# A change to a kernel

A Trainium2 kernel in Tile for eight cores. Each change is traced through the code before it is run; then its result is given, and at the end why.

## The inputs

From the reference program:

~~~python
kernel_name = 'mk_flamingo_gated_d1_seqx_r2_960585'
~~~

The reference program's inputs, by name, type and shape, before any split over the cores:

~~~text
x: bfloat16 [8, 512, 1024]
ctx_2048: bfloat16 [8, 512, 1024]
g_xattn: bfloat16 [1]
g_ffn: bfloat16 [1]
L0_xattn_ssm_kernel: bfloat16 [64, 1024]
L0_xattn_D: bfloat16 [64]
L0_ffn_G: bfloat16 [1024, 8]
L0_ffn_gate_w: bfloat16 [8, 128, 1024]
L0_ffn_up_w: bfloat16 [8, 128, 1024]
L0_ffn_down_w: bfloat16 [8, 1024, 128]
L0_ffn_lora_A: bfloat16 [8, 16, 1024]
L0_ffn_lora_B: bfloat16 [8, 1024, 16]
~~~

## The kernel

This version passes the check below.

~~~python
from concourse import bass, mybir
import concourse.tile as tile
from concourse.libnrt import (
    PhysicalAddress,
    TRN2_NUM_CORES_PER_NODE,
    get_dma_mask_from_physical,
    logical_to_physical_core_id,
)
BF = mybir.dt.bfloat16
F32 = mybir.dt.float32
ALU = mybir.AluOpType
ACTF = mybir.ActivationFunctionType
NB = 8
L = 1024
NK = 8
HC = 8
E = 8
GROUP = [list(range(8))]
def input_shard_spec():
    shard = ("core_a", "core_b", "hbm")
    return {
        "x": (None, shard, None),
        "ctx_2048": (None, shard, None),
        "L0_xattn_ssm_kernel": (shard, None),
        "L0_xattn_D": (shard,),
    }
def V(t, off, *dims):
    b = t[:]
    return bass.AP(b.tensor, b.offset + off, [b.ap[0], *[list(d) for d in dims]])
def D_(t, off, *dims):
    b = t[tuple(slice(None) for _ in t.shape)]
    return bass.AP(b.tensor, b.offset + off, [list(d) for d in dims])
NARM = 4 * TRN2_NUM_CORES_PER_NODE
def chip(arm):
    first = arm.logical - arm.logical % 8
    return [logical_to_physical_core_id(first + r, arm.node_id_4 & 1, trn_type="TRN2") for r in range(8)]
def to_root(arm):
    root = chip(arm)[0]
    me = arm.pa.phys
    return arm.logical % 8, root, get_dma_mask_from_physical(me, root)
def kernel(tc: tile.TileContext, ins: dict, outs: list) -> None:
    nc = tc.nc
    x, ctx = ins["x"], ins["ctx_2048"]
    ssm, Dv = ins["L0_xattn_ssm_kernel"], ins["L0_xattn_D"]
    out = outs[0]
    pid = nc.sync.partition_id()
    order = [2, 3, 4, 5, 6, 7, 0, 1]
    from contextlib import ExitStack
    with ExitStack() as st:
        const = st.enter_context(tc.sbuf_pool(name="const", bufs=1))
        xin = st.enter_context(tc.sbuf_pool(name="xin", bufs=1))
        tp_ = st.enter_context(tc.sbuf_pool(name="toep", bufs=1))
        rows = st.enter_context(tc.sbuf_pool(name="rows", bufs=2))
        scr = st.enter_context(tc.sbuf_pool(name="scr", bufs=3))
        kvp = st.enter_context(tc.sbuf_pool(name="kvp", bufs=2))
        small = st.enter_context(tc.sbuf_pool(name="small", bufs=3))
        ffn = st.enter_context(tc.sbuf_pool(name="ffn", bufs=2))
        x1p = st.enter_context(tc.sbuf_pool(name="x1p", bufs=3))
        rec = st.enter_context(tc.sbuf_pool(name="rec", bufs=1))
        ps_y = st.enter_context(tc.psum_pool(name="ps_y", bufs=2))
        ps_m = st.enter_context(tc.psum_pool(name="ps_m", bufs=2))
        ps_f = st.enter_context(tc.psum_pool(name="ps_f", bufs=4))
        ident = const.tile([128, 128], BF, name="ident")
        nc.gpsimd.memset(ident[:], 1.0)
        nc.gpsimd.affine_select(out=ident[:], in_=ident[:], pattern=[[-1, 128]], base=0,
                                channel_multiplier=1, compare_op=ALU.is_equal, fill=0.0)
        flip = const.tile([128, 128], BF, name="flip")
        nc.gpsimd.memset(flip[:], 1.0)
        nc.gpsimd.affine_select(out=flip[:], in_=flip[:], pattern=[[1, 128]], base=-127,
                                channel_multiplier=1, compare_op=ALU.is_equal, fill=0.0)
        ones = const.tile([128, 128], BF, name="ones")
        nc.gpsimd.memset(ones[:], 1.0 / L)
        cst = const.tile([128, 2], F32, name="cst")
        nhalf, euler = cst[:, 0:1], V(cst, 1, [0, E])
        nc.gpsimd.memset(nhalf, -0.5)
        nc.gpsimd.memset(cst[:, 1:2], 2.718281828459045)
        pieces = [(0, 0, L), (1, 0, L), (2, 0, 512), (2, 512, 512)] + [(3, c, 256) for c in range(0, L, 256)]
        in_sbuf = (2, 3)
        halved = [(3, 0), (3, 768)]
        nsem = len(pieces) + len(halved)
        lands = {}
        for i, (t, c0, w) in enumerate(pieces):
            if t in in_sbuf:
                land = rec.tile([128, 8, w], BF, name=f"land{i}")
                lands[t, c0] = i, land, land[:, 1:8, :]
            else:
                land = nc.dram_tensor(f"land{i}", [8, 8, 16, w], BF)
                lands[t, c0] = i, land, land[:, :, :, :]
        xt, ct, tt, S = {}, {}, {}, {}
        def spd(dma):
            if "sp" in S:
                tc.add_manual_dep(dma.ins, S["sp"].name, mybir.DependencyInfo(
                    mybir.DependencyClass.NoSync, mybir.DependencyReason.DATA), reason="load order")
            S["sp"] = dma.ins
        def load_rows(t, which="cx"):
            a, b = order[2 * t], order[2 * t + 1]
            for (src, d, nm) in ((ctx, ct, "ct"), (x, xt, "xt")):
                if nm[0] not in which:
                    continue
                tl = xin.tile([128, L], BF, name=f"{nm}{t}")
                if b == a + 1:
                    spd(nc.sync.dma_start(out=tl[:], in_=src[:, 8 * a:8 * a + 16, :].rearrange("b s l -> s b l")))
                else:
                    spd(nc.sync.dma_start(out=tl[0:64, :], in_=src[:, 8 * a:8 * a + 8, :].rearrange("b s l -> s b l")))
                    spd(nc.sync.dma_start(out=tl[64:128, :], in_=src[:, 8 * b:8 * b + 8, :].rearrange("b s l -> s b l")))
                d[t] = tl
        def load_toep(h):
            T = tp_.tile([128, L], BF, name=f"T{h}")
            if h == order[0]:
                nc.scalar.dma_start(out=T[:], in_=D_(ssm, h * L - 127, [1, 128], [1, L]))
            elif h == order[1]:
                spd(nc.sync.dma_start(out=T[:], in_=D_(ssm, h * L - 127, [1, 128], [1, L])))
            else:
                spd(nc.sync.dma_start(out=T[:], in_=D_(hpad, h * (L + 128) + 1, [1, 128], [1, L])))
            tt[h] = T
        hpad = nc.dram_tensor("hpad", [HC, 128 + L], BF)
        def pad_kernels():
            z = scr.tile([128, L], BF, name="scr")
            zero = const.tile([HC, 128], BF, name="zero")
            d8 = const.tile([HC, 1], BF, name="d8")
            nc.gpsimd.memset(zero[:], 0.0)
            nc.gpsimd.dma_start(out=z[0:HC, :], in_=ssm[:, :])
            nc.gpsimd.dma_start(out=d8[:], in_=D_(Dv, 0, [1, HC], [1, 1]))
            S["z"] = z, zero, d8
        def store_pad():
            z, zero, d8 = S["z"]
            nc.gpsimd.tensor_tensor(z[0:HC, 0:1], z[0:HC, 0:1], d8[:], ALU.add)
            nc.gpsimd.dma_start(out=hpad[:, 0:128], in_=zero[:])
            nc.gpsimd.dma_start(out=hpad[:, 128:], in_=z[0:HC, :])
        def fix_toep(h):
            T = tt[h]
            nc.gpsimd.affine_select(out=T[:, 0:128], in_=T[:, 0:128], pattern=[[1, 128]], base=-127,
                                    channel_multiplier=1, compare_op=ALU.is_ge, fill=0.0)
            return nc.vector.scalar_tensor_tensor(out=T[:, 0:128], in0=flip[:], scalar=Dbc[:, h:h + 1],
                                                  in1=T[:, 0:128], op0=ALU.mult, op1=ALU.add)
        gv = const.tile([128, 2], BF, name="gv")
        Dbc = const.tile([128, HC], BF, name="Dbc")
        tg = const.tile([128, 2], F32, name="tg")
        load_toep(order[0])
        nc.scalar.activation(tg[:, 0:1], nhalf, ACTF.Silu)
        def load_consts():
            pad_kernels()
            spd(nc.sync.dma_start(out=gv[:, 0:1], in_=D_(ins["g_xattn"], 0, [0, 128], [1, 1])))
            spd(nc.sync.dma_start(out=gv[:, 1:2], in_=D_(ins["g_ffn"], 0, [0, 128], [1, 1])))
        Wg = const.tile([128, NK, E * 128], BF, name="Wg")
        Wu = const.tile([128, NK, E * 128], BF, name="Wu")
        Wx = const.tile([128, NK, 144], BF, name="Wx")
        Wd = const.tile([128, E + 1, L], BF, name="Wd")
        lbn, lbT = (V(lands[3, 768][1], L * j, [128, 8], [1, 128]) for j in range(2))
        gw = ins["L0_ffn_gate_w"][:, :, :].rearrange("e f h -> (e f) h")
        uw = ins["L0_ffn_up_w"][:, :, :].rearrange("e f h -> (e f) h")
        la = ins["L0_ffn_lora_A"][:, :, :].rearrange("e r h -> (e r) h")
        def load_wx():
            spd(nc.sync.dma_start(out=Wx[:, :, 128:136], in_=ins["L0_ffn_G"][:, :].rearrange("(k p) e -> p k e", p=128)))
            spd(nc.sync.dma_start_transpose(out=Wx[:, :, 0:128], in_=la))
        def load_w(W, w, hf):
            spd(nc.sync.dma_start_transpose(out=W[:, :, hf * 512:hf * 512 + 512], in_=w[hf * 512:hf * 512 + 512, :]))
        def load_wd(hf):
            dw = ins["L0_ffn_down_w"][4 * hf:4 * hf + 4, :, :].rearrange("e h f -> (e h) f")
            b = Wd[:, 4 * hf:4 * hf + 4, :].rearrange("p e h -> p (e h)").unsqueeze(1)
            spd(nc.sync.dma_start_transpose(out=b, in_=dw))
        def load_lora_b():
            spd(nc.sync.dma_start(out=lbn, in_=ins["L0_ffn_lora_B"][:, :, :].rearrange("e (p q) r -> p e (q r)", p=128)))
        def prep_lora_b():
            lb2 = scr.tile([128, 8, 128], BF, name="scr")
            land = lands[3, 768][1]
            nc.gpsimd.tensor_copy(V(lb2, 0, [16, 8], [128, 8], [1, 16]), V(land, 0, [128, 8], [16, 8], [1, 16]))
            spd(nc.sync.dma_start_transpose(out=lbT, in_=lb2[:].rearrange("p q r -> p (q r)")))
        def place_lora_b():
            nc.scalar.copy(V(Wd, E * L, [8, 128], [1, 8]), V(lands[3, 768][1], L, [1, 128], [128, 8]))
        def load_xT(t):
            xT = xin.tile([128, NK, 128], BF, name=f"xT{t}")
            spd(nc.sync.dma_start_transpose(out=xT[:], in_=xt[t][:]))
            S["xT", t] = xT
        def wrap_k(t, h, eng, b0=0, b1=NK):
            kT = S["k", t]
            eng.tensor_copy(kT[:, h, b0:b1, 64:96], kT[:, h, b0:b1, 0:32])
        def k_rev(t):
            cr = S["cr", t] = scr.tile([128, L], BF, name="scr")
            nc.gpsimd.tensor_copy(V(cr, 0, [128, NK], [1, 128]), V(ct[t], 127, [128, NK], [-1, 128]))
        def k_rev0(h, b0, b1):
            if "cr0" not in S:
                S["cr0"] = scr.tile([128, L], BF, name="scr")
            o, i = (t[64 * h:64 * h + 64, :] for t in (S["cr0"], ct[0]))
            (nc.scalar.copy if h else nc.vector.tensor_copy)(
                bass.AP(o.tensor, o.offset + b0 * 128, [o.ap[0], [128, b1 - b0], [1, 128]]),
                bass.AP(i.tensor, i.offset + b0 * 128 + 127, [i.ap[0], [128, b1 - b0], [-1, 128]]))
        def k_T0(h, *cuts):
            if h == 0:
                S["k", 0] = rows.tile([128, 2, NK, 96], BF, name="kT")
            kT = S["k", 0]
            r = slice(64 * h, 64 * h + 64)
            ps = ps_m.tile([128, NK, 64], BF, name="m")
            for b0, b1 in cuts:
                for k in range(b0, b1):
                    nc.tensor.transpose(ps[:, k, :], S["cr0"][r, k * 128:(k + 1) * 128], ident[r, r])
                nc.scalar.copy(kT[:, h, b0:b1, 0:64], ps[:, b0:b1, :])
                if b1 < NK:
                    warm_pe(2)
        def k_T(t):
            kT = S["k", t] = rows.tile([128, 2, NK, 96], BF, name="kT")
            cr = S["cr", t]
            if t < 2:
                ps = ps_m.tile([128, NK, 128], BF, name="m")
                for k in range(NK):
                    nc.tensor.transpose(ps[:, k, :], cr[:, k * 128:(k + 1) * 128], ident[:])
                for h in range(2):
                    nc.scalar.copy(kT[:, h, :, 0:64], ps[:, :, h * 64:h * 64 + 64])
            else:
                for h in range(2):
                    spd(nc.sync.dma_start_transpose(out=kT[:, h, :, 0:64], in_=cr[h * 64:h * 64 + 64, :]))
        def k_wrap(t):
            for h in range(2):
                wrap_k(t, h, nc.gpsimd)
        def q_stats(t):
            xs = xt[t]
            stt = small.tile([128, 2, 6], F32, name="bst")
            mv = small.tile([128, 2], F32, name="mv")
            rs = small.tile([128, 1], F32, name="rs")
            for c in range(2):
                nc.vector.bn_stats(stt[:, c, :], xs[:, c * 512:(c + 1) * 512])
            nc.vector.bn_aggr(mv[:], stt[:])
            nc.gpsimd.tensor_scalar(rs[:], mv[:, 1:2], 1e-5, None, ALU.add)
            nc.gpsimd.tensor_tensor(rs[:], rs[:], nhalf, ALU.pow)
            nc.gpsimd.tensor_tensor(rs[:], rs[:], tg[:, 0:1], ALU.mult)
            S["st", t] = mv, rs
        def q_norm(t):
            mv, rs = S["st", t]
            qn = scr.tile([128, L], BF, name="scr")
            nc.vector.tensor_scalar(qn[:], xt[t][:], mv[:, 0:1], rs[:], ALU.subtract, ALU.mult)
            S["qn", t] = qn
        def q_T(t):
            qn = S["qn", t]
            qe = rows.tile([128, 2, NK, 128], BF, name="qe")
            if t < 2:
                ps2 = ps_m.tile([128, NK, 128], BF, name="m")
                for k in range(NK):
                    nc.tensor.transpose(ps2[:, k, :], qn[:, k * 128:(k + 1) * 128], ident[:])
            for h in range(2):
                if t < 2:
                    nc.scalar.copy(qe[:, h, :, 32:96], ps2[:, :, h * 64:h * 64 + 64])
                else:
                    spd(nc.sync.dma_start_transpose(out=qe[:, h, :, 32:96], in_=qn[h * 64:h * 64 + 64, :]))
            x1T = x1p.tile([128, NK, 128], BF, name="x1T")
            S["row", t] = qe, x1T
        def q_wrap(t):
            qe = S["row", t][0]
            for h in range(2):
                nc.gpsimd.tensor_copy(qe[:, h, :, 8:32], qe[:, h, :, 72:96])
                S["wrap", t] = nc.gpsimd.tensor_copy(qe[:, h, :, 96:128], qe[:, h, :, 32:64]).ins
        def kvm(i, b0=0, b1=NK):
            t, hh = divmod(i, 2)
            kT = S["k", t]
            if b0 == 0:
                S["kv", i] = kvp.tile([128, NK, 288], BF, name="kv")
            kv = S["kv", i]
            ko = hh * NK * 96 + b0 * 96
            n = b1 - b0
            nc.vector.tensor_tensor(V(kv, b0 * 288, [288, n], [64, 4], [1, 64]),
                                    V(kT, ko, [96, n], [0, 4], [1, 64]),
                                    V(kT, ko, [96, n], [8, 4], [1, 64]), ALU.mult)
            if b1 == NK:
                ko = hh * NK * 96
                nc.vector.tensor_tensor(V(kv, 256, [288, NK], [1, 32]),
                                        V(kT, ko, [96, NK], [1, 32]),
                                        V(kT, ko + 32, [96, NK], [1, 32]), ALU.mult)
        def conv(i, mid={}):
            T = tt[order[i]]
            kv = S["kv", i]
            ye = kvp.tile([128, NK, 4, 88], BF, name="ye")
            y4 = kvp.tile([128, NK, 32], BF, name="y4")
            for p in range(4):
                yb = ps_y.tile([128, 2, 256], F32, name="y")
                for d in range(2 * p + 2):
                    lhsT = T[:, d * 128:(d + 1) * 128]
                    if d <= 2 * p:
                        nc.tensor.matmul(yb[:], lhsT, kv[:, 2 * p - d:2 * p - d + 2, 0:256],
                                         start=d == 0, stop=False)
                    else:
                        nc.tensor.matmul(yb[:, 1, :], lhsT, kv[:, 0, 0:256], start=False, stop=True)
                nc.scalar.copy(V(ye, 2 * p * 352 + 24, [352, 2], [88, 4], [1, 64]),
                               V(yb, 0, [256, 2], [64, 4], [1, 64]))
                nc.scalar.copy(V(ye, 2 * p * 352 + 88, [352, 2], [88, 3], [1, 24]),
                               V(yb, 64 + 40, [256, 2], [64, 3], [1, 24]))
                if p in mid:
                    mid[p]()
            b4 = ps_m.tile([128, NK, 32], F32, name="m")
            for d in range(NK):
                nc.tensor.matmul(b4[:, d:NK, :], T[:, d * 128:(d + 1) * 128], kv[:, 0:NK - d, 256:288],
                                 start=d == 0, stop=d == NK - 1)
            nc.scalar.copy(y4[:], b4[:])
            S["y", i] = ye, y4
        def prod_y4(i, eng):
            t, hh = divmod(i, 2)
            qe = S["row", t][0]
            ye, y4 = S["y", i]
            Z = S["w", i] = kvp.tile([128, NK, 8, 64], BF, name="Z")
            eng.tensor_tensor(V(Z, 256, [512, NK], [32, 2], [1, 32]),
                              V(y4, 0, [32, NK], [0, 2], [1, 32]),
                              V(qe, hh * NK * 128 + 64, [128, NK], [32, 2], [1, 32]), ALU.mult)
        def prod_mul(i):
            t, hh = divmod(i, 2)
            qe = S["row", t][0]
            ye, y4 = S["y", i]
            qo = hh * NK * 128
            if ("w", i) not in S:
                prod_y4(i, nc.vector)
            Z = S["w", i]
            nc.vector.tensor_tensor(V(Z, 0, [512, NK], [64, 4], [1, 64]),
                                    V(ye, 24, [352, NK], [88, 4], [1, 64]),
                                    V(qe, qo + 32, [128, NK], [8, 4], [1, 64]), ALU.mult)
            nc.vector.tensor_tensor(V(Z, 320, [512, NK], [64, 3], [1, 64]),
                                    V(ye, 88 + 16, [352, NK], [80, 3], [1, 64]),
                                    V(qe, qo + 24, [128, NK], [-8, 3], [1, 64]), ALU.mult)
        def prod_sum(i):
            prod_sum1(i)
            prod_sum2(i)
        def prod_sum1(i):
            Z = S["w", i]
            nc.vector.tensor_tensor(V(Z, 0, [512, NK], [1, 256]), V(Z, 0, [512, NK], [1, 256]),
                                    V(Z, 256, [512, NK], [1, 256]), ALU.add)
        def prod_sum2(i):
            Z = S["w", i]
            nc.vector.tensor_tensor(V(Z, 256, [512, NK], [1, 128]), V(Z, 0, [512, NK], [1, 128]),
                                    V(Z, 128, [512, NK], [1, 128]), ALU.add)
            nc.vector.tensor_tensor(Z[:, :, 6, :], Z[:, :, 4, :], Z[:, :, 5, :], ALU.add)
            t, hh = divmod(i, 2)
            x1T = S["row", t][1]
            nc.vector.tensor_tensor(x1T[:, :, hh * 64:hh * 64 + 64], S["xT", t][:, :, hh * 64:hh * 64 + 64],
                                    S["w", i][:, :, 6, :], ALU.add)
        def prod(i):
            prod_mul(i)
            prod_sum(i)
        def ffn_pre(t):
            x1T = S["row", t][1]
            pre = S["pre", t] = scr.tile([128, L], BF, name="scr")
            nc.gpsimd.tensor_tensor(pre[:, 0:512], V(x1T, 0, [1, 512]), V(x1T, 512, [1, 512]), ALU.add)
            nc.gpsimd.tensor_tensor(pre[:, 512:768], pre[:, 0:256], pre[:, 256:512], ALU.add)
            nc.gpsimd.tensor_tensor(pre[:, 768:896], pre[:, 512:640], pre[:, 640:768], ALU.add)
        def ffn_mean(t):
            x1T = S["row", t][1]
            mean = ps_m.tile([128, 128], F32, name="m")
            nc.tensor.matmul(mean[:], ones[:], S["pre", t][:, 768:896], start=True, stop=True)
            xc = ffn.tile([128, NK, 128], BF, name="xc")
            nc.vector.tensor_tensor(xc[:], x1T[:], V(mean, 0, [0, NK], [1, 128]), ALU.subtract)
            S["xc", t] = xc
        def ffn_sq(t):
            sq = scr.tile([128, NK, 128], BF, name="scr")
            nc.scalar.activation(sq[:], S["xc", t][:], ACTF.Square)
            S["sq", t] = sq
        def ffn_ms(t):
            xc, sq = S["xc", t], S["sq", t]
            ms = ps_m.tile([128, 137], F32, name="m")
            for k in range(NK):
                nc.tensor.matmul(ms[:, 136:137], sq[:, k, :], ones[:, 0:1], start=k == 0, stop=k == NK - 1)
            for k in range(NK):
                nc.tensor.matmul(ms[:, 0:136], xc[:, k, :], Wx[:, k, 0:136], start=k == 0, stop=k == NK - 1)
            rstd = small.tile([128, 1], F32, name="rstd")
            nc.vector.tensor_scalar(rstd[:], ms[:, 136:137], 1e-5, None, ALU.add)
            nc.gpsimd.tensor_tensor(rstd[:], rstd[:], nhalf, ALU.pow)
            S["rstd", t] = ms, rstd
        def ffn_exp(t):
            ms, rstd = S["rstd", t]
            lg = small.tile([128, E], F32, name="lg")
            nc.vector.tensor_scalar(lg[:], ms[:, 128:136], rstd[:], None, ALU.mult)
            m8 = small.tile([128, 8], F32, name="m8")
            nc.vector.max(m8[:], lg[:])
            nc.vector.tensor_scalar(lg[:], lg[:], m8[:, 0:1], None, ALU.subtract)
            ex = small.tile([128, E], F32, name="ex")
            nc.gpsimd.tensor_tensor(ex[:], euler, lg[:], ALU.pow)
            S["ms", t] = ms, rstd, m8, ex
        def ffn_wr(t):
            ms, rstd, m8, ex = S["ms", t]
            sm = small.tile([128, 1], F32, name="sm")
            nc.vector.reduce_sum(sm[:], ex[:], axis=mybir.AxisListType.X)
            nc.vector.max(m8[:], ex[:])
            nc.vector.memset(m8[:, 2:8], -1.0)
            wr = small.tile([128, E], F32, name="wr")
            nc.vector.match_replace(wr[:], m8[:], ex[:], 0.0)
            nc.vector.tensor_tensor(wr[:], ex[:], wr[:], ALU.subtract)
            nc.vector.reciprocal(sm[:], sm[:])
            nc.vector.tensor_scalar(sm[:], sm[:], rstd[:], tg[:, 1:2], ALU.mult, ALU.mult)
            nc.vector.tensor_scalar(wr[:], wr[:], sm[:], None, ALU.mult)
            S["ffn", t] = S["row", t][1], S["xc", t], ms, rstd, wr
        def slot(e):
            return 4 if e == E else e + (e > 3)
        def ffn_gu(t, e0, n, between=None, now=True):
            x1T, xc, ms, rstd, wr = S["ffn", t]
            if e0 == 0:
                gd = ffn.tile([128, (E + 1) * 128], BF, name="gd")
                gT = ffn.tile([128, E + 1, 128], BF, name="gT")
                S["g", t] = x1T, gd, gT
            x1T, gd, gT = S["g", t]
            w = n * 128
            g = ps_f.tile([128, w], F32, name="f")
            u = ps_f.tile([128, w], F32, name="f")
            for k in range(NK):
                nc.tensor.matmul(g[:], xc[:, k, :], Wg[:, k, e0 * 128:e0 * 128 + w],
                                 start=k == 0, stop=k == NK - 1)
            if between:
                between()
            for k in range(NK):
                nc.tensor.matmul(u[:], xc[:, k, :], Wu[:, k, e0 * 128:e0 * 128 + w],
                                 start=k == 0, stop=k == NK - 1)
            S["gu", t, e0] = g, u
            if now:
                ffn_gd(t, e0, n)
        def ffn_gd(t, e0, n):
            x1T, xc, ms, rstd, wr = S["ffn", t]
            x1T, gd, gT = S["g", t]
            g, u = S["gu", t, e0]
            w = n * 128
            if e0 == 0:
                nc.vector.tensor_tensor(V(gd, slot(E) * 128, [16, 8], [1, 16]), V(ms, 0, [16, 8], [1, 16]),
                                        V(wr, 0, [1, 8], [0, 16]), ALU.mult)
            sg = ffn.tile([128, w], BF, name="sg")
            nc.scalar.activation(sg[:], g[:], ACTF.Silu, scale=rstd[:])
            for e in range(n):
                nc.vector.tensor_scalar(sg[:, e * 128:(e + 1) * 128], sg[:, e * 128:(e + 1) * 128],
                                        wr[:, e0 + e:e0 + e + 1], None, ALU.mult)
            nc.vector.tensor_tensor(gd[:, slot(e0) * 128:slot(e0) * 128 + w], u[:], sg[:], ALU.mult)
        def ffn_tp(t, es):
            x1T, gd, gT = S["g", t]
            s0, n = slot(es[0]), len(es)
            if t == 0:
                spd(nc.sync.dma_start_transpose(out=gT[:, s0:s0 + n, :], in_=gd[:, s0 * 128:(s0 + n) * 128]))
                return
            gp = (ps_m if t == 3 else ps_f).tile([128, 5, 128], BF, name="m" if t == 3 else "f")
            for j in range(n):
                nc.tensor.transpose(gp[:, j, :], gd[:, (s0 + j) * 128:(s0 + j + 1) * 128], ident[:])
            nc.scalar.copy(gT[:, s0:s0 + n, :], gp[:, 0:n, :])
        def ffn_o(t, c0, w, es=(0, 1, 2, 3, E, 4, 5, 6, 7), o=None):
            x1T, gd, gT = S["g", t]
            if o is None:
                o = ps_f.tile([128, w], F32, name="f")
                for k in range(w // 128 if t == 3 else 0):
                    nc.tensor.matmul(o[:, k * 128:(k + 1) * 128], x1T[:, c0 // 128 + k, :], ident[:],
                                     start=k == 0, stop=False)
            for e in es:
                nc.tensor.matmul(o[:], gT[:, slot(e), :], Wd[:, e, c0:c0 + w],
                                 start=e == 0 and t < 3, stop=e == 7)
            return o
        def x1_rows(t):
            x1T = S["row", t][1]
            spd(nc.sync.dma_start_transpose(out=xt[t][:].rearrange("p (k l) -> p k l", k=NK),
                                            in_=x1T[:].rearrange("p k s -> p (k s)")))
        def ffn_out(t, c0, w, o, eng):
            dst = lands[t, c0][1][:, 0, :] if t in in_sbuf else ct[t][:, c0:c0 + w]
            if eng == nc.gpsimd:
                nc.scalar.copy(dst, o[:])
                eng.tensor_tensor(dst, dst, xt[t][:, c0:c0 + w], ALU.add)
            elif eng == nc.scalar:
                eng.copy(dst, o[:])
            elif t == 3:
                eng.tensor_copy(dst, o[:])
            else:
                eng.tensor_tensor(dst, o[:], xt[t][:, c0:c0 + w], ALU.add)
            if t in in_sbuf:
                send(t, dst, c0, w)
        def send(t, ob, c0, w):
            slot, land, dest = lands[t, c0]
            parts = [(slot, 0, 128)]
            if (t, c0) in halved:
                parts = [(slot, 0, 64), (len(pieces) + halved.index((t, c0)), 64, 128)]
            if "cc" not in S:
                S["cc"] = st.enter_context(tc.collective(
                    replica_groups=GROUP, shared_outs=[d for _, _, d in lands.values()], sems=nsem + 1))
                for sig in S["cc"].barrier_signals:
                    tc.add_manual_dep(sig, S["gate"].name, mybir.DependencyInfo(
                        mybir.DependencyClass.NoSync, mybir.DependencyReason.DATA), reason="after the last transpose")
            cc = S["cc"]
            own = 1 if t in in_sbuf else 0
            for arm in tc.SwitchCoreId([mybir.EngineType.Pool], n=NARM):
                me, root, mask = to_root(arm)
                pa = PhysicalAddress.from_phys(root)
                for sem, p0, p1 in parts if me >= own else ():
                    to = land[p0:p1, me, :] if t in in_sbuf else land[:, me, :, :].rearrange("b s l -> s b l")
                    cc.remote_dma(to, ob[p0:p1, :], remote_sem=cc.sems[sem], pid=pa.pnc, routing_id=pa.rid,
                                  dma_engine_mask=mask, local_sem=cc.sems[nsem] if t == 3 else None)
                if t == 3 and c0 + w == L and me >= own:
                    mine = [lands[k][1][:, 0, :] for k in lands if k[0] == 3]
                    sent = len(mine) + sum(k[0] == 3 for k in halved)
                    cc.wait_inc(cc.sems[nsem], sent * bin(mask).count("1"),
                                acquire_for_writing=mine, block_collective=True)
                if me == 0:
                    total = sum(bin(get_dma_mask_from_physical(q, root)).count("1") for q in chip(arm)[own:])
                    for sem, p0, p1 in parts:
                        cc.wait_inc(cc.sems[sem], total, acquire=[land[p0:p1, 1:8, :] if t in in_sbuf else dest])
            s0 = order[2 * t] * 8
            if t in in_sbuf:
                for _, p0, p1 in parts:
                    nc.sync.dma_start(out=D_(out, (s0 + p0 // 8) * L + c0, [L, (p1 - p0) // 8], [64 * L, 64], [1, w]),
                                      in_=land[p0:p1, :, :], cond=pid == 0)
            else:
                for q in range(2):
                    nc.sync.dma_start(
                        out=out[4 * q:4 * q + 4, :, c0:c0 + w].rearrange("b (r s) l -> (b r) s l", r=8)[:, s0:s0 + 16, :],
                        in_=land[4 * q:4 * q + 4, :, :, :].rearrange("b r s l -> (b r) s l"), cond=pid == 0)
        ct[0] = xin.tile([128, L], BF, name="ct0")
        for j in range(2):
            h = order[j]
            spd(nc.sync.dma_start(out=ct[0][64 * j:64 * j + 64, :], in_=ctx[:, 8 * h:8 * h + 8, :].rearrange("b s l -> s b l")))
        spd(nc.sync.dma_start(out=Dbc[:], in_=D_(Dv, 0, [0, 128], [1, HC])))
        load_rows(0, "x")
        load_toep(order[1])
        load_consts()
        load_rows(1)
        wsrc = Wd[:, E, 0:256]
        nc.vector.memset(wsrc, 1.0)
        def warm_pe(n):
            sink = ps_f.tile([128, 512], F32, name="f")
            for _ in range(n):
                nc.tensor.matmul(sink[:, 0:256], wsrc[:, 0:128], wsrc, start=True, stop=True)
        PE, DVE, POOL, ACT = (mybir.EngineType.PE, mybir.EngineType.DVE, mybir.EngineType.Pool,
                              mybir.EngineType.Activation)
        early, late = (0, 1, 2, 3, E), (4, 5, 6, 7)
        with tc.manual_schedule(engines={PE, DVE, POOL, ACT}):
            warm_pe(11)
            k_rev0(0, 0, 2)
            k_rev0(0, 2, NK)
            k_T0(0, (0, 2), (2, NK))
            wrap_k(0, 0, nc.vector, 0, 2)
            fix_toep(order[0])
            kvm(0, 0, 2)
            wrap_k(0, 0, nc.vector, 2, NK)
            kvm(0, 2, 4)
            kvm(0, 4, NK)
            k_rev0(1, 0, NK)
            warm_pe(3)
            nc.scalar.activation(tg[:], gv[:], ACTF.Tanh)
            fix_toep(order[1])
            store_pad()
            load_xT(0)
            load_rows(2)
            load_wx()
            load_toep(order[2])
            load_toep(order[3])
            k_rev(1)
            conv(0, {1: lambda: k_T0(1, (0, NK)), 2: lambda: k_T(1)})
            q_stats(0)
            wrap_k(0, 1, nc.vector)
            kvm(1)
            q_norm(0)
            k_wrap(1)
            q_stats(1)
            kvm(2)
            load_lora_b()
            load_w(Wg, gw, 0)
            load_xT(1)
            q_norm(1)
            conv(1, {0: lambda: q_T(0), 2: lambda: q_T(1)})
            q_wrap(0)
            prod_y4(0, nc.gpsimd)
            prod(0)
            q_wrap(1)
            k_rev(2)
            prod_y4(1, nc.gpsimd)
            load_w(Wu, uw, 0)
            k_T(2)
            k_wrap(2)
            kvm(3)
            conv(2)
            load_toep(order[4])
            load_toep(order[5])
            load_rows(3)
            prod(1)
            kvm(4)
            load_w(Wg, gw, 1)
            prep_lora_b()
            ffn_pre(0)
            conv(3)
            prod_y4(2, nc.gpsimd)
            prod_mul(2)
            load_xT(2)
            load_w(Wu, uw, 1)
            conv(4, {0: lambda: ffn_mean(0), 2: lambda: ffn_sq(0)})
            prod_sum(2)
            k_rev(3)
            prod_y4(3, nc.gpsimd)
            q_stats(2)
            kvm(5)
            ffn_ms(0)
            q_norm(2)
            q_T(2)
            ffn_exp(0)
            place_lora_b()
            load_wd(0)
            prod_mul(3)
            q_wrap(2)
            ffn_wr(0)
            ffn_gu(0, 0, 4)
            ffn_tp(0, early)
            load_wd(1)
            prod_sum(3)
            ffn_pre(1)
            ffn_gu(0, 4, 4)
            ffn_tp(0, late)
            conv(5)
            prod(4)
            k_T(3)
            k_wrap(3)
            load_toep(order[6])
            load_toep(order[7])
            load_xT(3)
            x1_rows(0)
            x1_rows(1)
            ffn_mean(1)
            o0 = ffn_o(0, 0, 512, early)
            ffn_sq(1)
            kvm(6)
            o1 = ffn_o(0, 512, 512, early)
            ffn_o(0, 0, 512, late, o0)
            ffn_o(0, 512, 512, late, o1)
            prod_mul(5)
            ffn_ms(1)
            prod_sum1(5)
            ffn_exp(1)
            q_stats(3)
            prod_sum2(5)
            x1_rows(2)
            ffn_wr(1)
            q_norm(3)
            q_T(3)
            ffn_pre(2)
            ffn_out(0, 0, 512, o0, nc.gpsimd)
            ffn_out(0, 512, 512, o1, nc.gpsimd)
            q_wrap(3)
            S["gate"] = nc.gpsimd.tensor_tensor(S["st", 3][1][:], xt[2][:, 0:1], S["xT", 3][:, 0, 0:1], ALU.add).ins
        with tc.manual_schedule(engines={PE, DVE}):
            send(0, ct[0][:], 0, L)
            ffn_gu(1, 0, 4)
            kvm(7)
            conv(6)
            ffn_gu(1, 4, 4, lambda: (ffn_mean(2), ffn_tp(1, early)), now=False)
            ffn_sq(2)
            prod(6)
            ffn_gd(1, 4, 4)
            conv(7, {1: lambda: ffn_ms(2)})
            ffn_exp(2)
            prod_mul(7)
            ffn_wr(2)
            prod_sum(7)
            ffn_tp(1, late)
            for hf in range(2):
                ffn_out(1, hf * 512, 512, ffn_o(1, hf * 512, 512), nc.gpsimd)
            ffn_pre(3)
            send(1, ct[1][:], 0, L)
            ffn_gu(2, 0, 4)
            ffn_gu(2, 4, 4, lambda: ffn_tp(2, early))
            ffn_mean(3)
            ffn_sq(3)
            o0 = ffn_o(2, 0, 512, early)
            ffn_tp(2, late)
            o1 = ffn_o(2, 512, 512, early)
            ffn_out(2, 0, 512, ffn_o(2, 0, 512, late, o0), nc.vector)
            ffn_ms(3)
            ffn_exp(3)
            ffn_wr(3)
            ffn_out(2, 512, 512, ffn_o(2, 512, 512, late, o1), nc.vector)
            ffn_gu(3, 0, 4)
            ffn_gu(3, 4, 2)
            ffn_tp(3, early)
            ffn_gu(3, 6, 2, lambda: ffn_tp(3, (4, 5)))
            o0 = ffn_o(3, 0, 256, (*early, 4, 5))
            ffn_tp(3, (6, 7))
            o1 = ffn_o(3, 256, 256, (0, 1, 2))
            ffn_out(3, 0, 256, ffn_o(3, 0, 256, (6, 7), o0), nc.scalar)
            ffn_out(3, 256, 256, ffn_o(3, 256, 256, (3, E, 4, 5, 6, 7), o1), nc.vector)
            ffn_out(3, 512, 256, ffn_o(3, 512, 256), nc.scalar)
            ffn_out(3, 768, 256, ffn_o(3, 768, 256), nc.vector)
~~~

## The check

Each version is built for the chip and then run in the instruction-level simulator with its race detector on. The run must end, and the outputs must be finite and agree with the reference within bounds. A version can fail by a data race, a semaphore race, a deadlock, NaN or inf, wrong values, a read of memory that it has not written, or a refusal by the build. The simulator fills memory that was never written with NaN and refuses most reads of bytes that still belong to an earlier tile. Tile gives a tile its slot at its first write; tiles of one tag take their slots in the order in which the code first writes them, while other ready work may be reordered; a deadlock over slots is found when the kernel is built.

## Change 1, to the kernel above

~~~diff
--- before.py
+++ after.py
@@ -54,6 +54,7 @@
         scr = st.enter_context(tc.sbuf_pool(name="scr", bufs=3))
         kvp = st.enter_context(tc.sbuf_pool(name="kvp", bufs=2))
         small = st.enter_context(tc.sbuf_pool(name="small", bufs=3))
+        karp = st.enter_context(tc.sbuf_pool(name="karp", bufs=1))
         ffn = st.enter_context(tc.sbuf_pool(name="ffn", bufs=2))
         x1p = st.enter_context(tc.sbuf_pool(name="x1p", bufs=3))
         rec = st.enter_context(tc.sbuf_pool(name="rec", bufs=1))
@@ -264,32 +265,77 @@
                 nc.vector.tensor_tensor(V(kv, 256, [288, NK], [1, 32]),
                                         V(kT, ko, [96, NK], [1, 32]),
                                         V(kT, ko + 32, [96, NK], [1, 32]), ALU.mult)
+        def kar_T(i):
+            T = tt[order[i]]
+            S["TS", i] = V(tt[order[i - 4]], 0, [128, 5], [1, 128])
+            t3 = T[:].rearrange("p (d c) -> p d c", c=128)
+            nc.gpsimd.tensor_tensor(S["TS", i], t3[:, 1:6, :], t3[:, 3:8, :], ALU.add)
+        def kar_u(i, eng):
+            kv = S["kv", i]
+            ud = S["ud", i] = karp.tile([128, 2, 256], BF, name="ud")
+            eng.tensor_tensor(ud[:], kv[:, 0:2, 0:256], kv[:, 2:4, 0:256], ALU.subtract)
         def conv(i, mid={}):
             T = tt[order[i]]
             kv = S["kv", i]
             ye = kvp.tile([128, NK, 4, 88], BF, name="ye")
             y4 = kvp.tile([128, NK, 32], BF, name="y4")
-            for p in range(4):
+            S["y", i] = ye, y4
+            kar = ("ud", i) in S
+            def blk(d):
+                return T[:, d * 128:(d + 1) * 128]
+            def main(p):
+                return V(ye, 2 * p * 352 + 24, [352, 2], [88, 4], [1, 64])
+            def tail(p, src):
+                nc.scalar.copy(V(ye, 2 * p * 352 + 88, [352, 2], [88, 3], [1, 24]), src)
+            def by_groups(b):
+                return V(b, 0, [256, 2], [64, 4], [1, 64])
+            def last_four():
+                b4 = ps_m.tile([128, NK, 32], F32, name="m")
+                for d in range(NK):
+                    nc.tensor.matmul(b4[:, d:NK, :], blk(d), kv[:, 0:NK - d, 256:288],
+                                     start=d == 0, stop=d == NK - 1)
+                nc.scalar.copy(y4[:], b4[:])
+            def pair(yb, W, src, j, start=False, stop=False):
+                lo, md, hi = W
+                nc.tensor.matmul(yb[:], md, src[:, j:j + 2, 0:256], start=start, stop=False)
+                if lo is not None:
+                    nc.tensor.matmul(yb[:, 0, :], lo, src[:, j + 1, 0:256], start=False, stop=False)
+                nc.tensor.matmul(yb[:, 1, :], hi, src[:, j, 0:256], start=False, stop=stop)
+            for p in range(2 if kar else 4):
                 yb = ps_y.tile([128, 2, 256], F32, name="y")
                 for d in range(2 * p + 2):
-                    lhsT = T[:, d * 128:(d + 1) * 128]
                     if d <= 2 * p:
-                        nc.tensor.matmul(yb[:], lhsT, kv[:, 2 * p - d:2 * p - d + 2, 0:256],
+                        nc.tensor.matmul(yb[:], blk(d), kv[:, 2 * p - d:2 * p - d + 2, 0:256],
                                          start=d == 0, stop=False)
                     else:
-                        nc.tensor.matmul(yb[:, 1, :], lhsT, kv[:, 0, 0:256], start=False, stop=True)
-                nc.scalar.copy(V(ye, 2 * p * 352 + 24, [352, 2], [88, 4], [1, 64]),
-                               V(yb, 0, [256, 2], [64, 4], [1, 64]))
-                nc.scalar.copy(V(ye, 2 * p * 352 + 88, [352, 2], [88, 3], [1, 24]),
-                               V(yb, 64 + 40, [256, 2], [64, 3], [1, 24]))
+                        nc.tensor.matmul(yb[:, 1, :], blk(d), kv[:, 0, 0:256], start=False, stop=True)
+                nc.scalar.copy(main(p), by_groups(yb))
+                tail(p, V(yb, 64 + 40, [256, 2], [64, 3], [1, 24]))
                 if p in mid:
                     mid[p]()
-            b4 = ps_m.tile([128, NK, 32], F32, name="m")
-            for d in range(NK):
-                nc.tensor.matmul(b4[:, d:NK, :], T[:, d * 128:(d + 1) * 128], kv[:, 0:NK - d, 256:288],
-                                 start=d == 0, stop=d == NK - 1)
-            nc.scalar.copy(y4[:], b4[:])
-            S["y", i] = ye, y4
+            if kar:
+                ud, TS = S["ud", i], S["TS", i]
+                yp = ps_y.tile([128, 2, 256], F32, name="y")
+                pair(yp, [blk(3), blk(4), blk(5)], ud, 0, start=True, stop=True)
+                P = karp.tile([128, 2, 256], BF, name="P")
+                nc.scalar.copy(P[:], yp[:])
+                last_four()
+                y2 = ps_y.tile([128, 2, 256], F32, name="y")
+                pair(y2, [None, blk(0), blk(1)], kv, 4, start=True)
+                pair(y2, [TS[:, j, :] for j in (0, 1, 2)], kv, 2, stop=True)
+                if 2 in mid:
+                    mid[2]()
+                y3 = ps_y.tile([128, 2, 256], F32, name="y")
+                pair(y3, [None, blk(0), blk(1)], kv, 6, start=True)
+                pair(y3, [blk(1), blk(2), blk(3)], kv, 4)
+                pair(y3, [TS[:, j, :] for j in (2, 3, 4)], kv, 0, stop=True)
+                def evict():
+                    for p, yb, op in ((2, y2, ALU.add), (3, y3, ALU.subtract)):
+                        nc.vector.tensor_tensor(main(p), by_groups(yb), by_groups(P), op)
+                        tail(p, V(ye, 2 * p * 352 + 24 + 88 + 40, [352, 2], [88, 3], [1, 24]))
+                S["evict", i] = evict
+            else:
+                last_four()
         def prod_y4(i, eng):
             t, hh = divmod(i, 2)
             qe = S["row", t][0]
@@ -303,6 +349,8 @@
             qe = S["row", t][0]
             ye, y4 = S["y", i]
             qo = hh * NK * 128
+            if ("evict", i) in S:
+                S["evict", i]()
             if ("w", i) not in S:
                 prod_y4(i, nc.vector)
             Z = S["w", i]
@@ -577,6 +625,7 @@
             prod_sum(2)
             k_rev(3)
             prod_y4(3, nc.gpsimd)
+            kar_T(5)
             q_stats(2)
             kvm(5)
             ffn_ms(0)
@@ -587,6 +636,8 @@
             load_wd(0)
             prod_mul(3)
             q_wrap(2)
+            prod_y4(4, nc.gpsimd)
+            kar_u(5, nc.gpsimd)
             ffn_wr(0)
             ffn_gu(0, 0, 4)
             ffn_tp(0, early)
@@ -608,9 +659,12 @@
             o0 = ffn_o(0, 0, 512, early)
             ffn_sq(1)
             kvm(6)
+            kar_u(6, nc.gpsimd)
+            kar_T(6)
             o1 = ffn_o(0, 512, 512, early)
             ffn_o(0, 0, 512, late, o0)
             ffn_o(0, 512, 512, late, o1)
+            prod_y4(5, nc.gpsimd)
             prod_mul(5)
             ffn_ms(1)
             prod_sum1(5)
@@ -622,6 +676,7 @@
             q_norm(3)
             q_T(3)
             ffn_pre(2)
+            kar_T(7)
             ffn_out(0, 0, 512, o0, nc.gpsimd)
             ffn_out(0, 512, 512, o1, nc.gpsimd)
             q_wrap(3)
@@ -630,6 +685,7 @@
             send(0, ct[0][:], 0, L)
             ffn_gu(1, 0, 4)
             kvm(7)
+            kar_u(7, nc.vector)
             conv(6)
             ffn_gu(1, 4, 4, lambda: (ffn_mean(2), ffn_tp(1, early)), now=False)
             ffn_sq(2)
~~~

### Trace

1. The hunks, in order.
 - New pool `karp`, bufs=1, with tags `ud` and `P`, each [128,2,256] BF.
 - `kar_T(i)`: Pool add writing five 128-column blocks over `tt[order[i - 4]]`. `kar_u(i)`: subtract into `ud`.
 - `conv`: when `ud` exists, only p=0,1 take the old loop. Then come PSUM `y` tiles `yp`, `y2`, `y3`, an SBUF `P`, and a deferred `evict`. `last_four` moves between `yp` and `y2`.
 - `prod_mul` calls `evict` before anything else.
 - Schedule: `kar_T(5)`, `prod_y4(4)`, `kar_u(5)`, `kar_u(6)`, `kar_T(6)`, `prod_y4(5)` and `kar_T(7)` on Pool; `kar_u(7)` on Vector before `conv(6)`.

2. Algebra. Let A_m be the 2x2 block matrix with blocks T(2m-1), T(2m), T(2m+1), and K0..K3 the pairs of `kv`. The old p=2 gives A0K2+A1K1+A2K0; p=3 gives A0K3+A1K2+A2K1+A3K0. `yp` uses blocks 3,4,5, so P=A2(K0-K1). `TS` adds `t3[:, 1:6, :]` and `t3[:, 3:8, :]`: T1+T3, T2+T4, T3+T5, T4+T6, T5+T7. `y2` is A0K2+(A1+A2)K1, with TS 0,1,2 on `kv` at 2; adding P gives the old value. `y3` is A0K3+A1K2+(A2+A3)K0, with TS 2,3,4 on `kv` at 0; subtracting P turns A2K0 into A2K1. Signs match `ALU.add` and `ALU.subtract`.

3. Inside `pair`: `md` feeds both halves, `lo` times src j+1 goes to half 0, `hi` times src j to half 1. For A0 the `lo` is None, as T(-1) is absent. The highest reads are `kv` 6:8, `ud` 0:2 and block 7 of T, all in bounds.

4. PSUM bits. Each of `yp`, `y2`, `y3` is 2x256 fp32 = 2 KiB, one bank. The Trainium skill's PSUM page says a first matmul with the clearing flag clears the bank's bits and overwrites. That matmul is the `md` one over all of `yb[:]`; later ones add over written columns. In `y2` and `y3` only the first pair has `start=True`. No second group opens in those banks.

5. Do the five blocks of TS destroy a kernel still needed? i=5 writes T of order[1], last read by `conv(1)`; i=6 writes order[2], last read by `conv(2)`; i=7 writes order[3], last read by `conv(3)`. All three convolutions precede the writes in the code. Tile tracks the write-after-read through the tensor. The toep tags are one per head, so no slot is reused. Sources: order[5] is loaded after `conv(2)`, order[6] and order[7] after `conv(5)`, ahead of `kar_T(6)` and `kar_T(7)`. Heads past the first two come from `hpad`, already zero-padded and with D added, so no `fix_toep` is missing.

6. Operand legality. Pool touches only SBUF in `kar_T`, `kar_u` and `prod_y4`. `evict` on Vector takes `yb` from PSUM and `P` from SBUF: one PSUM input, which the skill allows. Its output is SBUF BF.

7. The tail copy. For p=2 or 3 it reads per row offsets 152..175, 240..263, 328..351 and writes 88..111, 176..199, 264..287. Main wrote 24..87 of each 88-wide group, so the source is elements 40..63 of groups 1..3, matching the old `64 + 40`. Source and destination are disjoint. The tails follow the Vector write by a tracked dependency, and both precede the Z multiplies.

8. PSUM `y` slots, bufs=2, for `conv(5)`: yb0, yb1, then `yp` on yb0's slot after its ACT copies, `y2` on yb1's, `y3` on `yp`'s after the copy to `P`. `y2` and `y3` stay held until `evict`. For i=5 that is in `prod_mul(5)`, before `conv(6)`. For i=6 `prod(6)` precedes `conv(7)`; Vector's work before it needs only the PE results of `conv(6)` and `ffn_gu(1, 4, 4)` and earlier, all ahead of `conv(7)` on PE. For i=7 it is `prod_mul(7)`. No cycle.

9. `P`, one slot: P6 waits for evict 5, P7 for evict 6, both earlier in the code. ud6 waits for `conv(5)`, already written above it.

10. `ud` for 7: could `kar_u(7, nc.vector)` deadlock, being ahead of `conv(6)`, which still reads ud6? Vector stops there until the `yp` pair of `conv(6)` finishes. Before that pair PE runs `ffn_gu(1, 0, 4)` and p=0,1. These need xc, f slots freed by ACT copies, kv6, ud6 from Pool, and y slots freed by evict 5. The b4 tile comes after `yp`. The ACT copies of yb0 and yb1 need nothing from later Vector work. So PE reaches `yp`, ud6 is released, and Vector goes on: a stall, provided `manual_schedule` orders each engine by itself; its definition is not printed.

11. Z and y4. `prod_y4(4)` takes Z2's slot, freed by `prod_sum(2)` above. `prod_y4(5)` takes Z3's, freed by `prod_sum(3)`. Both read `qe` of row 2 after `q_wrap(2)` and y4 from a finished conv. For 6 and 7, `prod_mul` makes Z itself on Vector.

12. Callbacks: `conv(7, {1: ...})` fires in the p=0,1 loop; `conv(5)` and `conv(6)` have none. In `m`, ms(2) and b4 keep their order, and ms(1) ends in `ffn_gd(1, 0, 4)`.

13. Space per partition, small tiles rounded to 32 B. const 54688; xin 24576; toep 16384; rows 14336; scr 6144; kvp 37888; small 960; ffn 15360; x1p 6144; rec 32768. Sum 209248. `karp` adds 2048, giving 211296. The skill's usable size is about 208 KiB, so about 1,500 bytes remain, unless hidden reservations eat them.

14. Precision. `ud`, `TS` and `P` are rounded to BF, each a relative error near 2^-9, in sums where `ye` was already BF. The extra error is of the same kind; the bound is not printed, but no large cancellation is forced.

15. Weighing. No certain fault turned up. The riskiest new access is `kar_u(7)` on the single `ud` slot, closed by the `yp` pair in `conv(6)`, which needs no later Vector work. Lesser risks are the margin of about 1,500 bytes and rounding. The forecast is that the version should pass.

Verdict before the run: it passes the check (chance of passing: 77 in 100).

### Result

The version passed the check.

## Why change 1 passed

A near version failed with a data race:

~~~text
concourse.bass_interp.WorkerRaceCondition: Worker process crashed during simulation: 1 (exit code 1)
Worker 1 raised bass_rust.RaceCondition: Multi-core race on land4_151: prior op issued by core 0, current op issued by core 2 (detected on core 0)
WRITE(land4_151) without proper synchronization with prior op READ(land4_151) which is core 0 PE instruction #711, but this WRITE is only synchronized with core 0 PE instructions through #630.
Prior Instruction I-7817 :  PE Ldweights in=[dt.bfloat16@land4_151_set+512:[[2048, 128], [1, 128]]] tile_size=(128, 128) tile_position=(0, 0)  layer=timed_kernel
[cut]
~~~

From that version to this one:

~~~diff
--- before.py
+++ after.py
@@ -268,11 +268,7 @@
         def kar_T(i):
             T = tt[order[i]]
-            if i < 7:
-                TS = V(lands[3, 0][1], i % 3 * 640, [128, 5], [1, 128])
-            else:
-                TS = karp.tile([128, 5, 128], BF, name="TS")[:, :, :]
-            S["TS", i] = TS
+            S["TS", i] = V(tt[order[i - 4]], 0, [128, 5], [1, 128])
             t3 = T[:].rearrange("p (d c) -> p d c", c=128)
-            nc.gpsimd.tensor_tensor(TS, t3[:, 1:6, :], t3[:, 3:8, :], ALU.add)
+            nc.gpsimd.tensor_tensor(S["TS", i], t3[:, 1:6, :], t3[:, 3:8, :], ALU.add)
         def kar_u(i, eng):
             kv = S["kv", i]
~~~

The easiest place to break is where the summed kernels of `kar_T` are kept, since `conv(6)` and `conv(7)` read them late. `S["TS", i] = V(tt[order[i - 4]], 0, [128, 5], [1, 128])` puts them in a Toeplitz tile that only this core writes and that is absent from `shared_outs`. Its last old reader is `conv(i - 4)`, earlier in the code, and Tile orders that local reuse.

The near version used `V(lands[3, 0][1], i % 3 * 640, ...)`. `lands[3, 0]` is `land4`. For i=6 the start is 0, so block 4 covers elements 512 to 639, the `+512` Ldweights of the message. That is the `hi` weight of the last pair of `y3` in `conv(6)`. A peer with me=2 sends to `land[p0:p1, me, :]`, elements 512 to 767. The message names core 2 as the writer.

The barrier signals are tied to `S["gate"]`, which is written before the block that holds `conv(6)`. So the peers' permission likely does not cover that read: the message says the WRITE is synchronized only through PE #630, and the read is #711. The rule, from the code and the message, is that bytes peers write may be borrowed for work written before the collective is opened, here by `send(0, ct[0][:], 0, L)`, but not for work behind it, such as `conv(6)`, that nothing orders against the peers' writes. `lbn` and `lbT` on `lands[3, 768]` obey it: `place_lora_b()` stands before the collective is opened.

On a chip. No chip run of this version is shown, and a pass in the simulator leaves that open.

The trace in hindsight. The forecast was right. Step 5 decided it for the changed line: TS lies in T of order[1], order[2] and order[3], whose last readers are `conv(1)`, `conv(2)` and `conv(3)`. It did not ask whether a peer also writes those bytes; their absence from `shared_outs` answers that.

One detail of step 10 is false: "f slots freed by ACT copies". The slots that `ffn_gu(1, 0, 4)` follows likely come from `ffn_gu(0, 4, 4)`: its `g` is released by the Silu activation, its `u` by the Vector multiply, both earlier, so the conclusion stands. Step 13 recounts to 211296 bytes with about 1,500 left.

The pass settles, for the checker, the doubts over `manual_schedule`, hidden reservations and rounding in steps 10, 13 and 14.

To carry over. When a change borrows an idle buffer as scratch, check whether peers write it in a collective, and whether the last local read stands before the collective is opened.
